# A change to a kernel

A Trainium2 kernel in raw Bass. Each change is traced through the code before it is run; then its result is given, and at the end why.

## The inputs

From the reference program:

~~~python
kernel_name = 'mk_gnn_resnorm_d4_gnn_r32_26a0b7'
~~~

The reference program's inputs, by name, type and shape:

~~~text
x: float32 [3125, 128]
src: int32 [100000]
dst: int32 [100000]
edge_attr_16: float32 [100000, 16]
edge_weight1: float32 [100000, 1]
L0_gnn_q_w0: float32 [128, 128]
L0_gnn_q_b0: float32 [128]
L0_gnn_k_w0: float32 [128, 128]
L0_gnn_k_b0: float32 [128]
L0_gnn_v_w0: float32 [128, 128]
L0_gnn_v_b0: float32 [128]
L0_gnn_s_w0: float32 [128, 128]
L0_gnn_s_b0: float32 [128]
L0_gnn_q_w1: float32 [128, 128]
L0_gnn_q_b1: float32 [128]
L0_gnn_k_w1: float32 [128, 128]
L0_gnn_k_b1: float32 [128]
L0_gnn_v_w1: float32 [128, 128]
L0_gnn_v_b1: float32 [128]
L0_gnn_s_w1: float32 [128, 128]
L0_gnn_s_b1: float32 [128]
L1_gnn_W: float32 [128, 256]
L1_gnn_b: float32 [128]
L2_gnn_W_enc: float32 [128, 128]
L2_gnn_b_enc: float32 [128]
L2_gnn_W_ee: float32 [16, 128]
L2_gnn_b_ee: float32 [128]
L2_gnn_eps: float32 [3]
L2_gnn_W1: float32 [3, 128, 128]
L2_gnn_b1: float32 [3, 128]
L2_gnn_bn_gamma: float32 [3, 128]
L2_gnn_bn_beta: float32 [3, 128]
L2_gnn_bn_mean: float32 [3, 128]
L2_gnn_bn_var: float32 [3, 128]
L2_gnn_W2: float32 [3, 128, 128]
L2_gnn_b2: float32 [3, 128]
L3_gnn_W: float32 [128, 128]
L3_gnn_b: float32 [128]
L3_gnn_a: float32 [256]
L3_gnn_ln_w: float32 [128]
L3_gnn_ln_b: float32 [128]
~~~

## The kernel

This version passes the check below. Parts that the changes do not touch are left out, as marked.

~~~python
from contextlib import ExitStack
import concourse.bass as bass
from concourse import mybir
F32 = mybir.dt.float32
I32 = mybir.dt.int32
BF, F16 = mybir.dt.bfloat16, mybir.dt.float16
ALU = mybir.AluOpType
ACT = mybir.ActivationFunctionType
AX_X = mybir.AxisListType.X
P = 128
N = 3125
E = 100000
D = 128
HEADS = 8
CH = D // HEADS
EA = 16
NT = -(-N // P)
NP = NT * P
NODES_P = N // NT
# ... lines 20 to 24 left out
W = D + HEADS
BIG = 1e37
LN_EPS = 1e-5
# ... lines 28 to 30 left out
PAIR = 2 * P
# ... lines 32 to 34 left out
PAIRS = -(-E // PAIR)
TB = -(-PAIRS // P)
IT = PAIRS + NWIN
# ... lines 38 to 45 left out
CT = -(-E // P)
CI = (CT + GROUPS - 1 + 7) // 8 * 8
CH2 = CI // 2
class Chain:
    def __init__(self, eng, sem):
        self.eng, self.sem, self.n = eng, sem, 0
    def __call__(self, ins):
        self.n += 1
        ins.then_inc(self.sem, 1)
        self.eng.wait_ge(self.sem, self.n)
def later(eng, sem, value):
    if not isinstance(value, int) or value > 0:
        eng.wait_ge(sem, value)
def build(nc, a, out):
    ctx = ExitStack()
    with ctx:
        def sb(name, cols, dt=F32, parts=P):
            return ctx.enter_context(nc.sbuf_tensor(name, [parts, cols], dt))
        def sem(name):
            return ctx.enter_context(nc.semaphore(name))
        def dram(name, shape, dt=F32):
            return nc.dram_tensor(name, shape, dt, kind="Internal").ap()
        ident, shift_in, shift_back, upper, ones = (sb(n, P) for n in ("ident", "shift_in", "shift_back", "upper", "ones"))
        x = sb("x", NT * D)
        skip = sb("skip", NT * D)
        x3 = x[:, :].rearrange("p (t d) -> p t d", d=D)
        skip3 = skip[:, :].rearrange("p (t d) -> p t d", d=D)
# ... lines 73 to 76 left out
        bias = sb("bias", 512)
        small = sb("small", 1200)
        psum = ctx.enter_context(nc.psum_tensor("psum", [P, 8 * 512], F32))
# ... lines 80 to 84 left out
        def fresh(ph, *names):
            count[0] += 1
            sems = [nc.alloc_semaphore(f"{n}_{count[0]}") for n in names]
            def retire():
                for s in sems:
                    nc.gpsimd.sem_clear(s)
                    nc.release_semaphore(s)
            ph.callback(retire)
            return sems
# ... lines 94 to 103 left out
        def area(off, cols):
            return big[:, off:off + cols]
# ... lines 106 to 115 left out
        link, first, first_neg, cont_neg = take(IT), take(IT), take(IT), take(IT + 2)
# ... lines 117 to 138 left out
        rows_of, in_all, before = (small[:, 740 + k * NT:740 + (k + 1) * NT] for k in range(3))
# ... lines 140 to 149 left out
                def _(pool):
                    link_ = Chain(pool, pool_step)
                    for m, base, cm, step in ((ident, 0, 1, -1), (shift_in, -1, -1, 1), (shift_back, 1, -1, 1)):
                        link_(nc.gpsimd.memset(m[:, :], 0.0))
                        link_(nc.gpsimd.affine_select(out=m[:, :], in_=m[:, :], compare_op=ALU.not_equal, fill=1.0, base=base, pattern=[[step, P]], channel_multiplier=cm))
                    link_(nc.gpsimd.memset(ones[:, :], 1.0))
                    link_(nc.gpsimd.affine_select(out=upper[:, :], in_=ones[:, :], compare_op=ALU.is_gt, fill=0.0, base=0, pattern=[[1, P]], channel_multiplier=-1))
                @block.vector
                def _(dve):
                    nc.vector.memset(x[96:P, :], 0.0)
        with ExitStack() as ph:
# ... lines 161 to 192 left out
            step, made, to_pe, from_pe, edges_in, loc_out = fresh(ph, "lat_step", "lat_made", "lat_to_pe", "lat_from_pe", "edges_in", "loc_out")
            with nc.Block() as block:
                @block.gpsimd
                def _(pool):
                    nc.gpsimd.iota(thr, pattern=[[WN, NWIN - 1]], base=WN, channel_multiplier=0, allow_small_or_imprecise_dtypes=True).then_inc(made, 1)
                    nc.gpsimd.iota(tau, pattern=[[P, TB]], base=0, channel_multiplier=1, allow_small_or_imprecise_dtypes=True).then_inc(made, 1)
                    nc.gpsimd.iota(iota_i, pattern=[[1, LP]], base=0, channel_multiplier=0, allow_small_or_imprecise_dtypes=True).then_inc(made, 1)
                    nc.gpsimd.iota(tp, pattern=[[1, NT]], base=0, channel_multiplier=NT, allow_small_or_imprecise_dtypes=True).then_inc(made, 1)
                    nc.gpsimd.iota(not_last, pattern=[[0, 1]], base=0, channel_multiplier=1, allow_small_or_imprecise_dtypes=True).then_inc(made, 1)
                @block.sync
                def _(sp):
                    sp.wait_ge(step, 3)
                    for n, tile in (("dst", dst_n), ("src", src_n)):
                        t = tile.bitcast(I32)
                        for b in range(TB):
                            rows = min(P, PAIRS - 1 - b * P)
# ... lines 209 to 211 left out
                    for b in range(TB):
                        lo, hi = max(b * P - 1, 0), min((b + 1) * P - 1, PAIRS - 1)
                        at = 1 if b == 0 else 0
# ... lines 215 to 267 left out
                def _(dve):
                    link_ = Chain(dve, step)
                    bc = lambda c: c.unsqueeze(2).to_broadcast([P, TB, PAIR])
# ... lines 271 to 369 left out
        with ExitStack() as ph:
# ... lines 371 to 375 left out
            CB = -(-CT // P)
# ... lines 377 to 385 left out
            DW = NP + 8
# ... lines 387 to 394 left out
            upto = here(CB * DW // 2).bitcast(BF)
            thirds = [(0, 512), (512, 1024), (1024, CI)]
            step, made, edges_in, to_pe, from_pe, to_act, from_act, zero_out = fresh(
                ph, "cnt_step", "cnt_made", "cnt_edges_in", "cnt_to_pe", "cnt_from_pe", "cnt_to_act", "cnt_from_act", "zero_out")
            with nc.Block() as block:
                @block.gpsimd
                def _(pool):
                    nc.gpsimd.iota(iota_c, pattern=[[1, CI]], base=0, channel_multiplier=0, allow_small_or_imprecise_dtypes=True).then_inc(made, 1)
                    nc.gpsimd.iota(t_col, pattern=[[P, CB]], base=0, channel_multiplier=1, allow_small_or_imprecise_dtypes=True).then_inc(made, 1)
                    nc.gpsimd.iota(g_row, pattern=[[125, CI]], base=0, channel_multiplier=0, allow_small_or_imprecise_dtypes=True).then_inc(made, 1)
                    nc.gpsimd.iota(gd, pattern=[[1, DW]], base=-5, channel_multiplier=0, allow_small_or_imprecise_dtypes=True).then_inc(made, 1)
                    nc.gpsimd.iota(node, pattern=[[1, NT]], base=0, channel_multiplier=NT, allow_small_or_imprecise_dtypes=True).then_inc(made, 1)
                    nc.gpsimd.iota(col_k[:, 0:1], pattern=[[0, 1]], base=0, channel_multiplier=1, allow_small_or_imprecise_dtypes=True).then_inc(made, 1)
                    nc.gpsimd.iota(hi_pick, pattern=[[1, NT]], base=0, channel_multiplier=0, allow_small_or_imprecise_dtypes=True).then_inc(made, 1)
                    nc.gpsimd.iota(lanes, pattern=[[1, P], [0, 8]], base=0, channel_multiplier=0, allow_small_or_imprecise_dtypes=True).then_inc(made, 1)
                @block.sync
                def _(sp):
                    sp.wait_ge(step, 3)
                    for n, tile in (("dst", d_int), ("src", s_int)):
                        for b in range(CB):
                            rows = min(P, CT - 1 - b * P)
# ... lines 416 to 421 left out
                def _(act):
                    for n, k in enumerate((3, 0, 1, 2)):
                        act.wait_ge(to_act, n + 1)
                        nc.scalar.copy(digit[k], digit_i[k]).then_inc(from_act, 1)
                    act.wait_ge(from_pe, 2)
                    for k, (lo, hi) in enumerate(thirds):
                        nc.scalar.copy(lo_c[:, lo:hi], bank[3 + k][:, 0:hi - lo]).then_inc(from_act, 1)
# ... lines 429 to 527 left out
        def conv_edges(layer, slot_in, loc_in, q_in):
            with ExitStack() as ph:
# ... lines 530 to 557 left out
                with nc.Block() as block:
# ... lines 559 to 618 left out
                    def _(pe):
# ... lines 620 to 641 left out
                        at = windows_of(0)
                        for i in range(2):
                            ask(0, i, at[i])
                        for t in range(BATCHES + BEHIND):
# ... lines 646 to 686 left out
                            if t % 2 == 0 and t + 2 < BATCHES:
                                at = windows_of(t + 2)
# ... lines 689 to 746 left out
        def conv_finish(layer):
            with ExitStack() as ph:
# ... lines 749 to 758 left out
                ms, tm, top, upto, total, gs, gm = (here(IT + 2)[0:HEADS, :] for _ in range(7))
# ... lines 760 to 768 left out
                cleared, step, hots_done, to_pe, from_pe, to_act, from_act, sums_done, added, deg_ready = fresh(
                    ph, "side_cleared", "fin_step", "side_hots", "fin_to_pe", "fin_from_pe", "fin_to_act", "fin_from_act", "sums_done", "added", "deg_ready")
                with nc.Block() as block:
                    @block.gpsimd
                    def _(pool):
                        for t in range(NT):
                            nc.gpsimd.indirect_dma_start(out=agg[:, t, :], out_offset=None, in_=item_tab,
                                                         in_offset=bass.IndirectOffsetOnAxis(ap=last_item[:, t:t + 1], axis=0)).then_inc(g_in[t // U], 16)
# ... lines 777 to 790 left out
                    def _(act):
                        act.wait_ge(to_act, 1)
                        nc.scalar.activation(gs[:, 0:IT], gs[:, 0:IT], ACT.Exp, scale=SCALE).then_inc(from_act, 1)
                        nc.scalar.activation(gm[:, 0:IT], gm[:, 0:IT], ACT.Exp, scale=SCALE).then_inc(from_act, 1)
                    @block.tensor
                    def _(pe):
# ... lines 797 to 808 left out
                        for r, (lo, hi) in enumerate(rounds):
                            pe.wait_ge(hots_done, TB * (r + 1))
                            later(pe, added, 4 * (r - 1))
                            for t in range(lo, hi):
                                at = bank[4 + 2 * (r % 2) + (t - lo) // 3][:, (t - lo) % 3 * (W + HEADS):((t - lo) % 3 + 1) * (W + HEADS)]
# ... lines 814 to 817 left out
                    def _(dve):
# ... lines 819 to 854 left out
                        last = IT - (TB - 1) * P
# ... lines 856 to 880 left out
        def node_math(body, roots):
            with ExitStack() as ph:
                step, to_act, from_act = fresh(ph, "math_step", "to_act", "from_act")
                asked = []
                with nc.Block() as block:
                    @block.vector
                    def _(dve):
                        link = Chain(dve, step)
                        def on_act(func):
                            def run(src, dst, **kw):
                                asked.append((func, src, dst, kw))
                                nc.vector.engine_nop().then_inc(to_act, 1)
                                dve.wait_ge(from_act, len(asked))
                            return run
                        body(link, on_act)
                    @block.scalar
                    def _(act):
                        for n, (func, src, dst, kw) in enumerate(roots):
                            act.wait_ge(to_act, n + 1)
                            nc.scalar.activation(dst, src, func, **kw).then_inc(from_act, 1)
                assert [(f, k) for f, _, _, k in asked] == [(f, k) for f, _, _, k in roots]
        QUADS = [(t, min(t + 4, NT)) for t in range(0, NT, 4)]
# ... lines 903 to 910 left out
        def conv_linear(layer, source, slot_in, loc_in, q_in, scale_of=None, joined=None):
# ... lines 912 to 914 left out
            last = len(QUADS)
            q_out = dma_sems("q_out0", "q_out1", "q_out2")
            with ExitStack() as ph:
                pads, cast, rest = fresh(ph, "q_pads", "q_cast", "q_rest")
                kv_in, qs_in, step, joined_done, tr_done, copied, mm_done, evac, tab_out = fresh(
# ... lines 920 to 922 left out
                with nc.Block() as block:
                    @block.gpsimd
                    def _(pool):
                        if layer == 0:
                            nc.gpsimd.memset(q3[P - 32:P, :], 0.0).then_inc(pads, 1)
                        pool.wait_ge(tab_out, 16 * len(QUADS))
                        for b in range(FIRST):
                            kv_rows(b, slot_in)
# ... lines 931 to 1002 left out
                    def _(dve):
                        link = Chain(dve, step)
                        def kv_out(q):
                            lo, hi = pairs[q]
                            dve.wait_ge(mm_done, q + 1)
                            nc.vector.tensor_tensor(kv_n3[:, lo:hi, :], bank[2 + q % 6][:, 0:(hi - lo) * 2 * D].rearrange("p (t d) -> p t d", d=2 * D),
                                                    bias[:, 0:2 * D].unsqueeze(1).to_broadcast([P, hi - lo, 2 * D]), ALU.add).then_inc(evac, 1)
# ... lines 1010 to 1022 left out
                        def four_out(q, g, dst, at):
                            lo, hi = QUADS[g]
                            dve.wait_ge(mm_done, q + 1)
                            nc.vector.tensor_tensor(dst[:, lo:hi, :], bank[2 + q % 6][:, 0:(hi - lo) * D].rearrange("p (t d) -> p t d", d=D),
                                                    bias[:, at:at + D].unsqueeze(1).to_broadcast([P, hi - lo, D]), ALU.add).then_inc(evac, 1)
                        for n in range(last + 2):
                            if n < last:
                                four_out(many + n, n, q_n3, 2 * D)
                            for k in (1, 2):
                                g = n - k
                                if 0 <= g < last:
                                    lo, hi = QUADS[g]
                                    dve.wait_ge(cast, casts_at(k - 1, g))
                                    nc.vector.tensor_tensor(q_n3[:, lo:hi, :], q_n3[:, lo:hi, :], thirds_of[g % 3][:, 0:hi - lo, k - 1, :], ALU.subtract).then_inc(rest, 1)
                        for g in range(last):
                            four_out(many + last + g, g, skip3, 3 * D)
        R, EARLY = 9, 8
        counts = [area(k * NP, NP) for k in range(R)]
        def count_rows(v, cin):
            at = NT + v if v < 5 else v - 5
            nc.gpsimd.indirect_dma_start(out=counts[v % R], out_offset=None, in_=snap_tab,
                                         in_offset=bass.IndirectOffsetOnAxis(ap=own_at[:, at:at + 1], axis=0)).then_inc(cin[v % R], 16)
        def norm_linear(loads, joined, work3, scale_of=None, h_table=False, counts_to=None):
            mean, var, inv, root = (col25[:, k * NT:(k + 1) * NT] for k in range(4))
            last = len(QUADS)
            with ExitStack() as ph:
                w_in, step, centre, squared, varied, rooted, normed, tr_done, copied, mm_done, evac, h_ready, tab_out = fresh(
                    ph, "w_in", "norm_step", "centre", "squared", "varied", "rooted", "normed", "tr_done", "copied", "mm_done", "evac", "h_ready", "tab_out")
                turned = [stages[:, k * 512:(k + 1) * 512] for k in range(2)]
                with nc.Block() as block:
                    @block.gpsimd
                    def _(pool):
                        for v in range(EARLY if counts_to else 0):
                            count_rows(v, counts_to)
                    @block.sync
                    def _(sp):
                        for dst, src in loads:
                            sp.dma_start(dst, src).then_inc(w_in, 16)
                        later(sp, w_in, 16 * len(loads))
                        if h_table:
                            for g, (lo, hi) in enumerate(QUADS):
                                sp.wait_ge(h_ready, g + 1)
                                sp.dma_start(table(h_tab)[:, lo:hi, :], h_plus3[:, lo:hi, :]).then_inc(tab_out, 16)
                            sp.wait_ge(tab_out, 16 * len(QUADS))
                    @block.scalar
                    def _(act):
                        for n in range(last + 1):
                            if n > 0:
                                lo, hi = QUADS[n - 1]
                                act.wait_ge(varied, n)
                                nc.scalar.activation(root[:, lo:hi], var[:, lo:hi], ACT.Sqrt).then_inc(rooted, 1)
                            if n < last:
                                lo, hi = QUADS[n]
                                act.wait_ge(centre, n + 1)
                                for t in range(lo, hi):
                                    nc.scalar.activation(x3[:, t, :], work3[:, t, :], ACT.Square, bias=mean[:, t:t + 1], accum_out=var[:, t:t + 1]).then_inc(squared, 1)
                            if n > 0:
# ... lines 1080 to 1082 left out
                                nc.scalar.copy(turned[(n - 1) % 2][:, 0:(hi - lo) * D], bank[(n - 1) % 2][:, 0:(hi - lo) * D]).then_inc(copied, 1)
# ... lines 1084 to 1099 left out
                    def _(dve):
                        link = Chain(dve, step)
                        def centred(g):
# ... lines 1103 to 1106 left out
                        def spread_of(g):
                            lo, hi = QUADS[g]
                            dve.wait_ge(squared, hi)
                            nc.vector.tensor_scalar(var[:, lo:hi], var[:, lo:hi], 1.0 / D, LN_EPS, ALU.mult, ALU.add).then_inc(varied, 1)
                        def scaled(g):
                            lo, hi = QUADS[g]
                            dve.wait_ge(rooted, g + 1)
                            link(nc.vector.reciprocal(inv[:, lo:hi], root[:, lo:hi]))
                            for t in range(lo, hi):
                                nc.vector.tensor_scalar(x3[:, t, :], work3[:, t, :], mean[:, t:t + 1], inv[:, t:t + 1], ALU.add, ALU.mult).then_inc(normed, 1)
                        def product_out(g):
# ... lines 1118 to 1121 left out
                            nc.vector.tensor_tensor(skip3[:, lo:hi, :], bank[2 + g % 6][:, 0:(hi - lo) * D].rearrange("p (t d) -> p t d", d=D),
                                                    bias[:, 0:D].unsqueeze(1).to_broadcast([P, hi - lo, D]), ALU.add).then_inc(evac, 1)
                            if h_table:
                                dve.wait_ge(evac, g + 1)
                                nc.vector.tensor_tensor(h_plus3[:, lo:hi, :], skip3[:, lo:hi, :], b_edge.unsqueeze(1).to_broadcast([P, hi - lo, D]), ALU.add).then_inc(h_ready, 1)
# ... lines 1127 to 1168 left out
        agg_in = dma_sems(*[f"agg_in{g}" for g in range(len(QUADS))])
        def gine_edges(layer):
            with ExitStack() as ph:
# ... lines 1172 to 1181 left out
                with nc.Block() as block:
                    @block.gpsimd
                    def _(pool):
                        for j in range(UNITS):
                            later(pool, z_done, j - RING + 1)
                            for k in range(UNIT):
                                nc.gpsimd.indirect_dma_start(
                                    out=got[j % RING][:, k * D:(k + 1) * D], out_offset=None, in_=h_tab,
                                    in_offset=bass.IndirectOffsetOnAxis(ap=src_nat[:, UNIT * j + k:UNIT * j + k + 1], axis=0)).then_inc(edge_in[j % RING], 16)
                    @block.sync
                    def _(sp):
                        for j in range(UNITS):
                            sp.wait_ge(row_done, j + 1)
                            sp.dma_start(run_rows[:, UNIT * j * D:UNIT * (j + 1) * D], rows_out[j % ROWS]).then_inc(run_out[j % ROWS], 16)
                        for k in range(ROWS):
                            sp.wait_ge(run_out[k], 16 * (of_row(k) + (UNITS - 1 - k) // ROWS + 1))
                    @block.scalar
                    def _(act):
                        def rows(j):
                            act.wait_ge(run_done, j + 1)
                            later(act, run_out[j % ROWS], 16 * (of_row(j % ROWS) + j // ROWS))
                            nc.scalar.copy(rows_out[j % ROWS].rearrange("p (t f) -> p f t", f=D), sums_ft[j % DEEP].rearrange("p (f t) -> p f t", t=UNIT)).then_inc(row_done, 1)
                        for j in range(UNITS + 2):
                            if j < UNITS:
                                act.wait_ge(tr_done, j + 1)
                                later(act, mm_done, j - DEEP + 1)
                                nc.scalar.copy(ea_T[j % DEEP], bank[6 + j % 2][:, 0:P]).then_inc(copied, 1)
                                later(act, run_done, j - DEEP + 1)
                                nc.scalar.copy(inner_x[j % DEEP].rearrange("p (f t) -> p f t", t=UNIT), inner[:, UNIT * j:UNIT * (j + 1)].unsqueeze(1).to_broadcast([P, D, UNIT])).then_inc(spread, 1)
# ... lines 1211 to 1213 left out
                    def _(pe):
                        def turn(j):
                            later(pe, copied, j - 1)
                            nc.tensor.transpose(bank[6 + j % 2][:, 0:P], ea_nat[:, j * P:(j + 1) * P], ident[:, :]).then_inc(tr_done, 1)
# ... lines 1218 to 1234 left out
                    def _(dve):
# ... lines 1236 to 1247 left out
                        if layer == 0:
                            link = Chain(dve, before_step)
                            nc.vector.tensor_reduce(in_all[:, 0:1], edges_of, AX_X, ALU.add).then_inc(totalled, 1)
# ... lines 1251 to 1258 left out
                        for j in range(UNITS + 1):
# ... lines 1260 to 1266 left out
                            if j < UNITS:
                                dve.wait_ge(z_done, j + 1)
                                nc.vector.scalar_tensor_tensor(by_feature(msg[j % DEEP]), by_feature(msg[j % DEEP]), 0.0,
                                                               weight_nat[:, UNIT * j:UNIT * (j + 1)].unsqueeze(1).to_broadcast([P, D, UNIT]), ALU.max, ALU.mult).then_inc(m_done, 1)
# ... lines 1271 to 1275 left out
        def gine_nodes(layer):
            with ExitStack() as ph:
                w_in, step, tails_T, summed, carry_mm, carry_ready, norm_step, root, z_ready, z_done, copied, m1_done, y_done, m2_done, biased, h_ready, tab_out = fresh(
# ... lines 1279 to 1282 left out
                scale, shift = bnc[:, 0:1], bnc[:, 1:2]
# ... lines 1284 to 1287 left out
                with nc.Block() as block:
                    @block.sync
                    def _(sp):
                        sp.dma_start(w1, a["L2_W1"][layer]).then_inc(w_in, 16)
                        sp.dma_start(w2, a["L2_W2"][layer]).then_inc(w_in, 16)
                        sp.dma_start(bias[:, 0:D], a["L2_b2"][layer:layer + 1, :].to_broadcast([P, D])).then_inc(w_in, 16)
                        if layer < 2:
                            for g, (lo, hi) in enumerate(QUADS):
                                sp.wait_ge(h_ready, g + 1)
                                sp.dma_start(table(h_tab)[:, lo:hi, :], h_plus3[:, lo:hi, :]).then_inc(tab_out, 16)
                            sp.wait_ge(tab_out, 16 * len(QUADS))
                    @block.gpsimd
                    def _(pool):
                        for t in range(NT):
                            nc.gpsimd.indirect_dma_start(out=agg_d[:, t, :], out_offset=None, in_=run_tab,
                                                         in_offset=bass.IndirectOffsetOnAxis(ap=last_idx[:, t:t + 1], axis=0)).then_inc(agg_in[t // 4], 16)
                    @block.vector
                    def _(dve):
                        link = Chain(dve, step)
                        nc.vector.memset(tails[:, 0:1], 0.0)
                        nc.vector.tensor_scalar(bnc[:, 2:3], pick(3), LN_EPS, None, ALU.add).then_inc(norm_step, 1)
# ... lines 1309 to 1311 left out
                        nc.vector.tensor_tensor_scan(c_t, cont_row[:, :], tails[:, 0:P], 0.0, ALU.mult, ALU.add).then_inc(summed, 1)
# ... lines 1313 to 1318 left out
                        nc.vector.scalar_tensor_tensor(shift, bnc[:, 4:5], scale, pick(1), ALU.mult, ALU.add).then_inc(norm_step, 1)
                        dve.wait_ge(w_in, 48)
                        def own(g):
                            lo, hi = QUADS[g]
                            dve.wait_ge(agg_in[g], 16 * (hi - lo) * (layer + 1))
                            nc.vector.scalar_tensor_tensor(z_work3[:, lo:hi, :], skip3[:, lo:hi, :], epsb[:, 3:4], agg_d[:, lo:hi, :], ALU.mult, ALU.add).then_inc(z_ready, 1)
                        own(0)
                        for g, (lo, hi) in enumerate(QUADS):
                            if g + 1 < len(QUADS):
                                own(g + 1)
                            dve.wait_ge(m2_done, g + 1)
                            nc.vector.tensor_tensor(skip3[:, lo:hi, :], bank[4 + g % 2][:, 0:(hi - lo) * D].rearrange("p (t d) -> p t d", d=D),
                                                    bias[:, 0:D].unsqueeze(1).to_broadcast([P, hi - lo, D]), ALU.add).then_inc(biased, 1)
                            dve.wait_ge(biased, g + 1)
                            if layer < 2:
                                nc.vector.scalar_tensor_tensor(h_plus3[:, lo:hi, :], skip3[:, lo:hi, :], 0.0, b_edge.unsqueeze(1).to_broadcast([P, hi - lo, D]), ALU.max, ALU.add).then_inc(h_ready, 1)
                    @block.scalar
                    def _(act):
                        act.wait_ge(norm_step, 1)
                        nc.scalar.activation(bnc[:, 3:4], bnc[:, 2:3], ACT.Sqrt).then_inc(root, 1)
                        act.wait_ge(norm_step, 2)
                        for g, (lo, hi) in enumerate(QUADS):
# ... lines 1341 to 1343 left out
                            nc.scalar.copy(z_T[g % 2][:, 0:n], bank[g % 2][:, 0:n]).then_inc(copied, 1)
                            act.wait_ge(m1_done, g + 1)
                            later(act, m2_done, g - 1)
                            nc.scalar.activation(y_T[g % 2][:, 0:n], bank[2 + g % 2][:, 0:n], ACT.Relu, bias=shift, scale=scale).then_inc(y_done, 1)
                        for g, (lo, hi) in enumerate(QUADS):
                            act.wait_ge(h_ready if layer < 2 else biased, g + 1)
                            nc.scalar.activation(skip[:, lo * D:hi * D], skip[:, lo * D:hi * D], ACT.Relu)
                    @block.tensor
                    def _(pe):
                        nc.tensor.transpose(bank[6][:, 0:P], run[:, (RUN - 1) * D:RUN * D], ident[:, :]).then_inc(tails_T, 1)
                        pe.wait_ge(w_in, 48)
                        pe.wait_ge(summed, 1)
                        nc.tensor.matmul(bank[7][:, 0:D], c_t, w1, start=True, stop=True).then_inc(carry_mm, 1)
                        pe.wait_ge(carry_ready, 1)
                        def turn(g):
                            lo, hi = QUADS[g]
                            pe.wait_ge(z_ready, g + 1)
                            later(pe, copied, g - 1)
                            for t in range(lo, hi):
                                ins_ = nc.tensor.transpose(bank[g % 2][:, (t - lo) * P:(t - lo + 1) * P], z_work3[:, t, :], ident[:, :])
                            ins_.then_inc(z_done, 1)
                        for g, (lo, hi) in enumerate(QUADS):
# ... lines 1366 to 1378 left out
        def shares(link):
            link(nc.vector.tensor_scalar(den, agg[:, :, D:], 1e-30, None, ALU.max))
            link(nc.vector.reciprocal(den, den))
        def node_sums(link, lo, hi, work3):
            body = agg[:, lo:hi, 0:D].rearrange("p t (h c) -> p t h c", h=HEADS)
            link(nc.vector.tensor_tensor(body, body, den[:, lo:hi, :].unsqueeze(3).to_broadcast([P, hi - lo, HEADS, CH]), ALU.mult))
            link(nc.vector.tensor_tensor(work3[:, lo:hi, :], agg[:, lo:hi, 0:D], skip3[:, lo:hi, :], ALU.add))
# ... lines 1386 to 1389 left out
            else:
                conv_linear(1, work, conv_in, loc_in, q_in, shares, node_sums)
            conv_edges(c, conv_in, loc_in, q_in)
            if c == 0:
                conv_finish(0)
        conv_finish(1)
        norm_linear([(wgt[:, 0:D], a["L1_WT"][0:D, :]), (wgt[:, D:2 * D], a["L1_WT"][D:2 * D, :]), (bias[:, 0:D], a["L1_b"].to_broadcast([P, D]))],
                    node_sums, work3, shares, counts_to=mean_in)
        NPF = NP
        steep, flat, *e_buf = (area((R + k) * NPF, NPF) for k in range(4))
        tailoff = (R + 4) * NPF
# ... lines 1401 to 1406 stand in the diff
                if not attention:
                    idx_in, we_in = dma_sems("idx_in", "we_in")
                cleared, step, to_pe, from_pe = fresh(ph, "cleared", "gine_prep", "to_pe", "from_pe")
                zero = small[0:1, 900:900 + D]
                with nc.Block() as block:
                    @block.gpsimd
                    def _(pool):
                        for v in range(EARLY, NT + 5):
                            later(pool, mm_done, v - R + 1)
                            count_rows(v, cin)
                    @block.sync
                    def _(sp):
                        if not attention:
                            sp.wait_ge(cleared, 5)
                            for tile, flat_ in ((dst_nat, a["dst"]), (src_nat, a["src"]), (weight_nat, a["edge_weight"])):
                                for to, of in natural_parts(tile, flat_, 1):
                                    sp.dma_start(to, of).then_inc(idx_in, 16)
                            sp.dma_start(b_edge, a["L2_b_ee"].to_broadcast([P, D])).then_inc(we_in, 16)
# ... lines 1425 to 1428 left out
                            sp.dma_start(bias[:, 0:D], a["L2_b_enc"].to_broadcast([P, D])).then_inc(we_in, 16)
                            sp.dma_start(bn[:, :], a["L2_bn"]).then_inc(we_in, 16)
                            sp.dma_start(epsb[:, 0:3], a["L2_eps"].to_broadcast([P, 3])).then_inc(we_in, 16)
                            sp.wait_ge(we_in, 16 * 14)
                    @block.vector
                    def _(dve):
                        link = Chain(dve, step)
# ... lines 1436 to 1454 left out
                        def runs():
# ... lines 1456 to 1460 left out
                            link(nc.vector.tensor_reduce(colB[:, 2:3], vn1_nat, AX_X, ALU.add))
# ... lines 1462 to 1475 left out
                        def degrees():
                            link(nc.vector.tensor_scalar(inv_deg, deg, 1.0, None, ALU.max))
                            link(nc.vector.reciprocal(inv_deg, inv_deg))
                        between = {} if attention else {4: compared, 8: linked, 12: runs, 14: spread_out, 18: rows_back, 20: degrees}
                        if not attention:
                            clear()
                        def smaller(n):
                            later(dve, own_ready, n - 1)
                            nc.vector.scalar_tensor_tensor(e_buf[n % 2], steep, s2_gap[:, n:n + 1], flat, ALU.add, ALU.min).then_inc(least, 1)
                        if attention:
                            smaller(0)
                        for n in range(NT):
                            own, upto = counts[n % R], counts[(n + 5) % R]
                            if attention and n + 1 < NT:
                                smaller(n + 1)
# ... lines 1491 to 1506 stand in the diff
                            for n in range(NT):
                                act.wait_ge(least, n + 1)
                                nc.scalar.activation(e_buf[n % 2], e_buf[n % 2], ACT.Exp, bias=s2_flat[:, n:n + 1]).then_inc(e_ready, 1)
                    @block.tensor
                    def _(pe):
# ... lines 1512 to 1517 stand in the diff
                            if attention:
                                continue
                            if n == 4:
                                pe.wait_ge(to_pe, 1)
                                nc.tensor.matmul(bank[7][:, 0:1], shift_in[:, :], vn1_nat[:, J - 1:J], start=True, stop=True).then_inc(from_pe, 1)
                            if n == 8:
                                pe.wait_ge(to_pe, 2)
                                nc.tensor.matmul(bank[7][:, 1:2], shift_back[:, :], same_nat[:, 0:1], start=True, stop=True)
                                nc.tensor.matmul(bank[7][:, 2:3], shift_in[:, :], fs_nat[:, J - 1:J], start=True, stop=True).then_inc(from_pe, 1)
                            if n == 12:
                                pe.wait_ge(to_pe, 3)
                                for k in range(2):
                                    ins_ = nc.tensor.matmul(bank[7][:, (k + 1) * P:(k + 2) * P], srows[:, k * P:(k + 1) * P], ident[:, :], start=True, stop=True)
                                ins_.then_inc(from_pe, 1)
        agg_T = area(0, NPF)
        BANKS = -(-NP // 512)
        def turn_back(per_tile, after, attributes=False):
            with ExitStack() as ph:
                lifted, turned, joined, cleared, node_ids = fresh(ph, "lifted", "turned", "joined", "ea_cleared", "node_ids")
                with nc.Block() as block:
                    @block.gpsimd
                    def _(pool):
                        if attributes:
                            nc.gpsimd.memset(ea_nat[96:P, JTAIL * EA:], 0.0).then_inc(cleared, 1)
                            pool.wait_ge(cleared, 1)
                            nc.gpsimd.iota(takes, pattern=[[1, NT], [NT, P]], base=1, channel_multiplier=0, allow_small_or_imprecise_dtypes=True).then_inc(node_ids, 1)
                            pool.wait_ge(node_ids, 1)
                    @block.sync
                    def _(sp):
                        if attributes:
                            (to0, of0), (to1, of1), (to2, of2) = natural_parts(ea_nat, a["edge_attr"].rearrange("e c -> (e c)"), EA)
                            sp.dma_start(to0[0:96], of0[0:96]).then_inc(ea_in, 16)
                            sp.wait_ge(cleared, 1)
                            sp.dma_start(to0[96:112], of0[96:112]).then_inc(ea_in, 16)
                            sp.dma_start(to1, of1).then_inc(ea_in, 16)
                            sp.dma_start(to2, of2).then_inc(ea_in, 16)
                    @block.scalar
                    def _(act):
                        for k in range(0, BANKS, 2):
                            at = slice(512 * k, min(512 * (k + 1), NP))
                            nc.scalar.copy(agg_T[:, at], psum[:, at]).then_inc(lifted, 1)
                    @block.tensor
                    def _(pe):
                        pe.wait_ge(lifted, BANKS)
                        for t in range(NT):
                            per_tile(psum[:, t * D:(t + 1) * D], agg_T[:, t::NT]).then_inc(turned, 1)
                    @block.vector
                    def _(dve):
                        for k in range(1, BANKS, 2):
                            at = slice(512 * k, min(512 * (k + 1), NP))
                            nc.vector.tensor_copy(agg_T[:, at], psum[:, at]).then_inc(lifted, 1)
                        for t in range(NT):
                            dve.wait_ge(turned, min(4 * (t // 4) + 4, NT))
                            after(t).then_inc(joined, 1)
                        dve.wait_ge(joined, NT)
        by_src(x, False, mean_in)
        turn_back(lambda to, of: nc.tensor.matmul(to, of, wgt[:, D:2 * D], start=True, stop=True),
                  lambda t: nc.vector.scalar_tensor_tensor(skip3[:, t, :], psum[:, t * D:(t + 1) * D], inv_deg[:, t:t + 1], skip3[:, t, :], ALU.mult, ALU.add), attributes=True)
# ... lines 1576 to 1581 left out
        norm_linear([(wgt[:, 0:D], a["L3_WT"]), (bias[:, 0:D], a["L3_b"].to_broadcast([P, D])),
                                (a12[:, 0:D], a["L3_a"][:, 0:D].to_broadcast([P, D])), (a12[:, D:], a["L3_a"][:, D:].to_broadcast([P, D])),
                                (lnwb[:, 0:D], a["L3_ln_w"].to_broadcast([P, D])), (lnwb[:, D:], a["L3_ln_b"].to_broadcast([P, D]))], plus_x, work3, counts_to=gat_in)
        hh = area(8 * NPF, NPF)
        hh3 = hh.rearrange("p (t d) -> p t d", d=D)
        g_flat = area(0, NPF)
        with ExitStack() as ph:
            step, s_ready, s1_out, s1_in = fresh(ph, "gat_step", "s_ready", "s1_out", "s1_in")
            with nc.Block() as block:
                @block.sync
                def _(sp):
                    sp.wait_ge(s_ready, 1)
                    sp.dma_start(s1_tab.rearrange("a (p t) -> (a p) t", t=NT), s12[:, 0:NT]).then_inc(s1_out, 16)
                    sp.wait_ge(s1_out, 16)
                    sp.dma_start(flat, s1_tab.to_broadcast([P, NP])).then_inc(s1_in, 16)
                @block.vector
                def _(dve):
                    link = Chain(dve, step)
                    for k in range(2):
                        link(nc.vector.tensor_tensor(hh3, skip3, a12[:, k * D:(k + 1) * D].unsqueeze(1).to_broadcast([P, NT, D]), ALU.mult))
                        link(nc.vector.tensor_reduce(s12[:, k * NT:(k + 1) * NT], hh3, AX_X, ALU.add))
                        if k == 0:
                            nc.vector.engine_nop().then_inc(s_ready, 1)
                    link(nc.vector.tensor_scalar(s2_gap, s12[:, NT:], -0.8, None, ALU.mult))
                    link(nc.vector.tensor_scalar(s2_flat, s12[:, NT:], -0.2, None, ALU.mult))
                    dve.wait_ge(s1_in, 16)
# ... lines 1608 to 1648 stand in the diff
    a = {"x": c(i["x"]), "src": c(i["src"]), "dst": c(i["dst"]), "edge_attr": c(i["edge_attr_16"]), "edge_weight": c(np.asarray(i["edge_weight1"]).reshape(-1))}
    for n in "qkvs":
        for l in range(2):
            a[f"L0_{n}_w{l}"] = c(i[f"L0_gnn_{n}_w{l}"])
            a[f"L0_{n}_b{l}"] = c(np.asarray(i[f"L0_gnn_{n}_b{l}"]).reshape(1, -1))
    a["L1_WT"] = c(np.asarray(i["L1_gnn_W"]).T)
    a["L1_b"] = c(np.asarray(i["L1_gnn_b"]).reshape(1, -1))
    for n in ("W_enc", "W_ee", "W1", "W2", "b2"):
        a[f"L2_{n}"] = c(i[f"L2_gnn_{n}"])
    for n in ("b_enc", "b_ee", "eps"):
        a[f"L2_{n}"] = c(np.asarray(i[f"L2_gnn_{n}"]).reshape(1, -1))
    a["L2_bn"] = c(np.concatenate([np.asarray(i[f"L2_gnn_{n}"]).T for n in ("bn_gamma", "bn_beta", "bn_mean", "bn_var", "b1")], axis=1))
# ... lines 1661 to 1676 left out
~~~

## The check

Each version is built for the chip and then run in the instruction-level simulator with its race detector on. The run must end, and the outputs must be finite and agree with the reference within bounds. A version can fail by a data race, a semaphore race, a deadlock, NaN or inf, wrong values, a read of memory that it has not written, or a refusal by the build. The simulator fills memory that was never written with NaN and refuses most reads of bytes that still belong to an earlier tile. The race detector takes semaphore waits and drains, with what follows from them, as order. Queue order serves between TensorE's matmuls and transposes, except in the row-tile case below; on another engine it does not order a compute instruction's write after an earlier compute instruction's read, whatever the distance. It also counts as data races, when nothing orders them, two engines on one PSUM bank and 32-partition quadrant, reads included; two matmuls from different row tiles of one tiling mode into one bank and quadrant; and two Pool instructions in which different Q7 cores both read or both write the same 16 partitions, the cores being counted from each operand's start partition. A wait on an engine's compute instruction covers its earlier compute instructions. Most reads of SBUF or PSUM bytes last written under another tensor's name are refused, padding included.

## Change 1, to the kernel above

~~~diff
--- before.py
+++ after.py
@@ -1401,6 +1401,7 @@
         a12, s12, lnwb = (area(tailoff + o_, n_) for o_, n_ in ((0, 2 * D), (256, 2 * NT), (440, 2 * D)))
         s2_gap, s2_flat = small[:, 32:32 + NT], small[:, 64:64 + NT]
         inv_deg = s12[:, 0:NT]
+        PIECES = [(0, 1024), (1024, 2048), (2048, 2560), (2560, 3072), (3072, NP)]
         def by_src(feat, attention, cin):
             with ExitStack() as ph:
                 diff, own_ready, mm_done, e_ready, least = fresh(ph, "diff", "own_ready", "mm_done", "e_ready", "least")
@@ -1491,16 +1492,22 @@
                             if n < 5:
                                 dve.wait_ge(cin[n], 16)
                             dve.wait_ge(cin[(n + 5) % R], 16 * ((n + 5) // R + 1))
-                            if attention:
+                            if attention and n < NT - 1:
                                 nc.vector.tensor_tensor(own, upto, own, ALU.subtract).then_inc(diff, 1)
                                 dve.wait_ge(e_ready, n + 1)
                                 dve.wait_ge(diff, n + 1)
                                 nc.vector.scalar_tensor_tensor(own, e_buf[n % 2], 3e38, own, ALU.min, ALU.mult).then_inc(own_ready, 1)
+                            elif attention:
+                                dve.wait_ge(e_ready, n + 1)
+                                for k, (lo, hi) in enumerate(PIECES):
+                                    nc.vector.tensor_tensor(own[:, lo:hi], upto[:, lo:hi], own[:, lo:hi], ALU.subtract).then_inc(diff, 1)
+                                    dve.wait_ge(diff, n + k + 1)
+                                    nc.vector.scalar_tensor_tensor(own[:, lo:hi], e_buf[n % 2][:, lo:hi], 3e38, own[:, lo:hi], ALU.min, ALU.mult).then_inc(own_ready, 1)
                             else:
                                 nc.vector.scalar_tensor_tensor(own, upto, 1.0, own, ALU.mult, ALU.subtract, accum_out=edges_of[:, n:n + 1]).then_inc(diff, 1)
                             if n in between:
                                 between[n]()
-                        dve.wait_ge(own_ready if attention else diff, NT)
+                        dve.wait_ge(own_ready if attention else diff, NT - 1 + len(PIECES) if attention else NT)
                     @block.scalar
                     def _(act):
                         if attention:
@@ -1512,6 +1519,8 @@
                         for n in range(NT):
                             pe.wait_ge(own_ready if attention else diff, n + 1)
                             for lo in range(0, NP, 512):
+                                if attention and n == NT - 1:
+                                    pe.wait_ge(own_ready, n + 1 + [lo < hi for _, hi in PIECES].index(True))
                                 ins_ = nc.tensor.matmul(psum[:, lo:min(lo + 512, NP)], feat[:, n * D:(n + 1) * D], counts[n % R][:, lo:min(lo + 512, NP)],
                                                         start=n == 0, stop=True, skip_group_check=True)
                             ins_.then_inc(mm_done, 1)
@@ -1608,41 +1617,113 @@
                     link(nc.vector.tensor_scalar(steep, flat, -1.0, None, ALU.mult))
                     link(nc.vector.tensor_scalar(flat, flat, -0.2, None, ALU.mult))
         by_src(skip, True, gat_in)
-        turn_back(lambda to, of: nc.tensor.transpose(to, of, ident[:, :]),
-                  lambda t: nc.vector.tensor_reduce(small[:, 100 + t:101 + t], psum[:, t * D:(t + 1) * D], AX_X, ALU.add))
-        def gat_nodes(link, on_act):
-            ln_mean, ln_var, ln_inv, ln_tmp = (small[:, 100 + k * NT:100 + (k + 1) * NT] for k in range(4))
-            bc = lambda c: c.unsqueeze(2).to_broadcast([P, NT, D])
-            row = lambda r: r.unsqueeze(1).to_broadcast([P, NT, D])
-            def norm(src, dst, scratch, sqrt, summed=False):
-                if not summed:
-                    link(nc.vector.tensor_reduce(ln_mean, src, AX_X, ALU.add))
-                link(nc.vector.tensor_scalar(ln_mean, ln_mean, 1.0 / D, None, ALU.mult))
-                link(nc.vector.tensor_tensor(dst, src, bc(ln_mean), ALU.subtract))
-                link(nc.vector.tensor_tensor(scratch, dst, dst, ALU.mult))
-                link(nc.vector.tensor_reduce(ln_var, scratch, AX_X, ALU.add))
-                link(nc.vector.tensor_scalar(ln_var, ln_var, 1.0 / D, LN_EPS, ALU.mult, ALU.add))
-                sqrt(ln_var, ln_tmp)
-                link(nc.vector.reciprocal(ln_inv, ln_tmp))
-                link(nc.vector.tensor_tensor(dst, dst, bc(ln_inv), ALU.mult))
-            norm(psum[:, 0:NP].rearrange("p (t d) -> p t d", d=D), skip3, hh3, on_act(ACT.Sqrt), True)
-            link(nc.vector.tensor_tensor(skip3, skip3, row(lnwb[:, 0:D]), ALU.mult))
-            link(nc.vector.tensor_tensor(skip3, skip3, row(lnwb[:, D:]), ALU.add))
-            link(nc.vector.tensor_scalar(hh, skip[:, :], 0.0, None, ALU.min))
-            on_act(ACT.Exp)(hh, g_flat)
-            link(nc.vector.tensor_scalar(skip[:, :], skip[:, :], 0.0, -1.0, ALU.max, ALU.add))
-            link(nc.vector.tensor_tensor(skip[:, :], skip[:, :], g_flat, ALU.add))
-            link(nc.vector.tensor_tensor(hh3, skip3, x3, ALU.add))
-            norm(hh3, x3, skip3, on_act(ACT.Sqrt))
-        lv, lt = small[:, 100 + NT:100 + 2 * NT], small[:, 100 + 3 * NT:100 + 4 * NT]
-        node_math(gat_nodes, [(ACT.Sqrt, lv, lt, {}), (ACT.Exp, hh, g_flat, {}), (ACT.Sqrt, lv, lt, {})])
-        out_done = sem("out_done")
-        with nc.Block() as block:
-            @block.sync
-            def _(sp):
-                sp.dma_start(out.rearrange("(p t) d -> p (t d)", t=NT)[0:96, :], x[0:96, :]).then_inc(out_done, 16)
-                sp.dma_start(out.rearrange("(p t) d -> p (t d)", t=NT)[96:NODES_P, :], x[96:NODES_P, :]).then_inc(out_done, 16)
-                sp.wait_ge(out_done, 32)
+        elu_in, elu_out, grown = area(NPF, NPF), area(2 * NPF, NPF), area(3 * NPF, NPF)
+        elu_out3, grown3, elu_in3 = (t.rearrange("p (t d) -> p t d", d=D) for t in (elu_out, grown, elu_in))
+        aside = area(4 * NPF, 2 * D)
+        centre_w, centre_lnw = area(4 * NPF + 256, D), area(4 * NPF + 512, D)
+        var1, inv1, var2, inv2, off2, mean2 = (small[:, 100 + k * NT:100 + (k + 1) * NT] for k in range(6))
+        lnw_row, lnb_row = lnwb[:, 0:D], lnwb[:, D:]
+        ACT_SQUARES = [t for t in range(NT) if t % 2 == 0]
+        ACT_SCALES = [t for t in range(NT) if t % 4 == 3]
+        with ExitStack() as ph:
+            step, lifted, weights, centred, squared_a, squared_v, vared, rooted, weighted, least, grew, summed, squared2, vared2, rooted2, off_ready, scaled_a, scaled_v, out_done = fresh(
+                ph, "final_step", "lifted", "final_weights", "centred", "squares_by_act", "squares_by_dve", "vared", "rooted", "weighted", "least", "grew", "summed",
+                "squared2", "vared2", "rooted2", "off_ready", "scaled_by_act", "scaled_by_dve", "out_done")
+            with nc.Block() as block:
+                @block.sync
+                def _(sp):
+                    rows = out.rearrange("(p t) d -> p t d", t=NT)
+                    for g, (lo, hi) in enumerate(QUADS):
+                        sp.wait_ge(scaled_v, sum(t < hi and t not in ACT_SCALES for t in range(NT)))
+                        later(sp, scaled_a, sum(t < hi for t in ACT_SCALES))
+                        sp.dma_start(rows[:, lo:hi, :], x3[0:NODES_P, lo:hi, :]).then_inc(out_done, 16)
+                    sp.wait_ge(out_done, 16 * len(QUADS))
+                @block.scalar
+                def _(act):
+                    for k in range(0, BANKS, 2):
+                        at = slice(512 * k, min(512 * (k + 1), NP))
+                        nc.scalar.copy(agg_T[:, at], psum[:, at]).then_inc(lifted, 1)
+                    for t in ACT_SQUARES:
+                        act.wait_ge(centred, t + 1)
+                        nc.scalar.activation(aside[:, 0:D], psum[:, t * D:(t + 1) * D], ACT.Square, accum_out=var1[:, t:t + 1]).then_inc(squared_a, 1)
+                    act.wait_ge(vared, 1)
+                    nc.scalar.activation(inv1, var1, ACT.Sqrt).then_inc(rooted, 1)
+                    for g in range(len(QUADS) + 1):
+                        if g < len(QUADS):
+                            lo, hi = QUADS[g]
+                            act.wait_ge(least, g + 1)
+                            nc.scalar.activation(elu_out[:, lo * D:hi * D], elu_in[:, lo * D:hi * D], ACT.Exp).then_inc(grew, 1)
+                        if g > 0:
+                            lo, hi = QUADS[g - 1]
+                            act.wait_ge(summed, g)
+                            for t in range(lo, hi):
+                                nc.scalar.activation(aside[:, 0:D], grown3[:, t, :], ACT.Square, bias=mean2[:, t:t + 1], accum_out=var2[:, t:t + 1]).then_inc(squared2, 1)
+                    act.wait_ge(vared2, 1)
+                    nc.scalar.activation(inv2, var2, ACT.Sqrt).then_inc(rooted2, 1)
+                    act.wait_ge(off_ready, 1)
+                    for t in ACT_SCALES:
+                        nc.scalar.activation(x3[:, t, :], grown3[:, t, :], ACT.Identity, bias=off2[:, t:t + 1], scale=inv2[:, t:t + 1]).then_inc(scaled_a, 1)
+                @block.tensor
+                def _(pe):
+                    pe.wait_ge(lifted, BANKS)
+                    pe.wait_ge(weights, 2)
+                    for t in range(NT):
+                        nc.tensor.matmul(psum[:, t * D:(t + 1) * D], agg_T[:, t::NT], centre_w, start=True, stop=True).then_inc(centred, 1)
+                    for t in range(NT):
+                        if t % 4 == 0:
+                            last = min(t + 4, NT)
+                            pe.wait_ge(squared_a, sum(k < last for k in ACT_SQUARES))
+                            later(pe, squared_v, sum(k < last and k not in ACT_SQUARES for k in range(NT)))
+                        nc.tensor.matmul(psum[:, t * D:(t + 1) * D], agg_T[:, t::NT], centre_lnw, start=True, stop=True).then_inc(weighted, 1)
+                @block.vector
+                def _(dve):
+                    link = Chain(dve, step)
+                    for k in range(1, BANKS, 2):
+                        at = slice(512 * k, min(512 * (k + 1), NP))
+                        nc.vector.tensor_copy(agg_T[:, at], psum[:, at]).then_inc(lifted, 1)
+                    nc.vector.tensor_scalar(centre_w, ident[:, :], -1.0 / D, None, ALU.add).then_inc(weights, 1)
+                    dve.wait_ge(weights, 1)
+                    nc.vector.tensor_tensor(centre_lnw, centre_w, lnw_row, ALU.mult).then_inc(weights, 1)
+                    count_v = 0
+                    for t in range(NT):
+                        if t in ACT_SQUARES:
+                            continue
+                        dve.wait_ge(centred, t + 1)
+                        nc.vector.scalar_tensor_tensor(aside[:, D:], psum[:, t * D:(t + 1) * D], 1.0, psum[:, t * D:(t + 1) * D], ALU.mult, ALU.mult, accum_out=var1[:, t:t + 1]).then_inc(squared_v, 1)
+                        count_v += 1
+                        dve.wait_ge(squared_v, count_v)
+                    dve.wait_ge(squared_a, len(ACT_SQUARES))
+                    nc.vector.tensor_scalar(var1, var1, 1.0 / D, LN_EPS, ALU.mult, ALU.add).then_inc(vared, 1)
+                    dve.wait_ge(rooted, 1)
+                    link(nc.vector.reciprocal(inv1, inv1))
+                    for g in range(len(QUADS) + 1):
+                        if g < len(QUADS):
+                            lo, hi = QUADS[g]
+                            for t in range(lo, hi):
+                                dve.wait_ge(weighted, t + 1)
+                                ins_ = nc.vector.scalar_tensor_tensor(skip3[:, t, :], psum[:, t * D:(t + 1) * D], inv1[:, t:t + 1], lnb_row, ALU.mult, ALU.add)
+                                if t < hi - 1:
+                                    ins_.then_inc(step, 1)
+                                    link.n += 1
+                            link(ins_)
+                            nc.vector.tensor_scalar(elu_in[:, lo * D:hi * D], skip[:, lo * D:hi * D], 0.0, None, ALU.min).then_inc(least, 1)
+                        if g > 0:
+                            lo, hi = QUADS[g - 1]
+                            at = slice(lo * D, hi * D)
+                            dve.wait_ge(grew, g)
+                            link(nc.vector.scalar_tensor_tensor(grown[:, at], elu_out[:, at], -1.0, skip[:, at], ALU.add, ALU.max))
+                            link(nc.vector.tensor_tensor(grown[:, at], grown[:, at], x[:, at], ALU.add))
+                            link(nc.vector.tensor_reduce(mean2[:, lo:hi], grown3[:, lo:hi, :], AX_X, ALU.add))
+                            nc.vector.tensor_scalar(mean2[:, lo:hi], mean2[:, lo:hi], -1.0 / D, None, ALU.mult).then_inc(summed, 1)
+                    dve.wait_ge(squared2, NT)
+                    nc.vector.tensor_scalar(var2, var2, 1.0 / D, LN_EPS, ALU.mult, ALU.add).then_inc(vared2, 1)
+                    dve.wait_ge(rooted2, 1)
+                    dve.wait_ge(summed, len(QUADS))
+                    link(nc.vector.reciprocal(inv2, inv2))
+                    nc.vector.tensor_tensor(off2, mean2, inv2, ALU.mult).then_inc(off_ready, 1)
+                    for t in range(NT):
+                        if t not in ACT_SCALES:
+                            nc.vector.tensor_scalar(x3[:, t, :], grown3[:, t, :], mean2[:, t:t + 1], inv2[:, t:t + 1], ALU.add, ALU.mult).then_inc(scaled_v, 1)
 def layout(i):
     import numpy as np
     c = np.ascontiguousarray
~~~

### Trace

1. The diff, hunk by hunk.
 - Hunk 1 adds `PIECES`, five column ranges of NP = 25·128 = 3200.
 - Hunk 2 splits the last trip (n = 24) of the attention path on the Vector engine. It touches `counts`, `e_buf`, `diff` and `own_ready`.
 - Hunk 3 adds waits on `own_ready` before the last matmuls on TensorE.
 - Hunk 4 replaces `turn_back`, `gat_nodes`, `node_math` and the output block by one block. It touches all seven used PSUM banks, `small[:, 100:250]`, `big` up to 4·3200+640 and at `lnwb`, `x`, `skip`, `grown` and 19 semaphores.

2. Pieces: do the counts of `diff` and `own_ready` match? For n = 0..23 each rises once, to 24. At n = 24, piece k raises `diff` to 25+k and `dve.wait_ge(diff, n + k + 1)` asks 25+k. `own_ready` then reaches 25..29. The closing wait is NT - 1 + 5 = 29. The counts agree.

3. Does TensorE read only finished pieces? For lo = 0, 512, 1024, 1536, 2048, 2560, 3072 the index is 0, 0, 1, 1, 2, 3, 4, so the waits are 25, 25, 26, 26, 27, 28, 29. Each 512-wide slice (the last is 128 wide) lies inside its piece. `own` is `counts[6]` and `upto` is `counts[29 % 9 = 2]`, which are separate buffers. The `e_ready` wait of 25 precedes the first multiply. These two hunks hold.

4. Is the new arithmetic the same? `by_src` leaves feature by node in PSUM, and it is copied to `agg_T`. `agg_T[:, t::NT]` as stationary operand times (ident - 1/D) gives the node rows minus their mean. `centre_lnw` scales column j by lnw[j], and `inv1` and `lnb_row` complete the norm. For s > 0, max(exp(0)-1, s) = s. For s < 0, exp(s)-1 is at least s. So `ALU.max` gives the ELU. Then `x` is added, and mean2 = -sum/D serves as bias for Square and as the added scalar. off2 = mean2·inv2 fits the Identity form. The algebra holds.

5. Areas: `agg_T` takes 0..3200, `elu_in`, `elu_out` and `grown` reach 12800, and the scratch and weights take 12800..13440. `lnwb` starts at 13·3200+440 = 42040, so it is not overwritten. `aside` columns 0:128 belong to ScalarE and 128:256 to the Vector engine. `small[:, 100:250]` lies past `s2_flat`, which ends at 89. Each of the six vectors is written before its reader's wait.

6. Lifting: ScalarE copies banks 0, 2, 4, 6 and the Vector engine copies 1, 3, 5. `pe.wait_ge(lifted, BANKS)` asks 7 = 4+3, so no matmul overwrites an uncopied bank. `weights` reaches 2 before TensorE needs it. Both close.

7. Now the first matmul pass. Tile t occupies 512 bytes per partition at `psum[:, t * D:(t + 1) * D]`, so tiles 0-3 share bank 0, tiles 4-7 bank 1, and tile 24 sits alone in bank 6. TensorE runs
 `for t in range(NT): nc.tensor.matmul(psum[...], ..., centre_w, ...).then_inc(centred, 1)`
 with no wait between tiles. ScalarE does `act.wait_ge(centred, t + 1)` and reads tile t. At t = 0 the wait is met by the first matmul alone. Does anything hold the matmul of tile 1, in bank 0 and on all four quadrants, until that read ends? TensorE's next wait on `squared_a` comes only in the second pass. Nothing orders them. The Trainium skill (PSUM) states that a TensorE write and a ScalarE read in one bank and quadrant collide even at disjoint columns. This is a bank conflict. The removed `turn_back` waited `min(4 * (t // 4) + 4, NT)`, a whole bank, before its Vector read.

8. Middle trip: t = 12 waits for 13 and reads bank 3, while matmuls 13, 14 and 15 write bank 3. Last trip: t = 24 waits for 25 and is the bank's only tile, so it is clean against the first pass. The fault recurs in banks 0 to 5.

9. ScalarE against the Vector engine: ScalarE reads tiles 0 and 2, the Vector engine reads tiles 1 and 3, all in bank 0. The Vector engine waits only on `centred` and its own `squared_v`; ScalarE waits only on `centred`. Neither waits on the other, so this pair is a second conflict, reads included.

10. Second pass: at t = 0 TensorE waits `squared_a` ≥ 2 and `squared_v` ≥ 2, which covers the readers of bank 0. But the Vector engine then uses `dve.wait_ge(weighted, t + 1)` and reads tile 0 while tile 1 may be being written. In principle that is the same conflict. The interposed `dve.wait_ge(rooted, 1)` delays the Vector engine, yet it orders nothing of this pass.

11. Operand legality: the Vector square takes `psum[:, t * D:(t + 1) * D]` as both tensor inputs. The Trainium skill (PSUM) says a Vector instruction may take one tensor input from PSUM, and that a second is read as zeros with no error. On the chip, odd entries of `var1` would be wrong. Whether the builder refuses it is not shown. It is a second fault that could surface earlier, as a refusal.

12. Do the waits finish? In `out` order, quad 0 needs `scaled_v` 3 and `scaled_a` 1. The totals are 19 and 6. `link.n` counts the non-final increments of a quad, so `Chain` waits on the right totals. The quads give `grew` and `summed` seven each. `squared2` reaches 25. No cycle appears.

13. Ranking: the unordered accesses of steps 7 and 9 stand on every schedule, beginning at tile 0. The double PSUM operand is either a refusal or wrong values, and the printed lines do not show a refusal. The forecast is a data race on a PSUM bank, first between the `centred` matmuls and the squares that read the same bank.

Verdict before the run: it fails with a data race (chance of passing: 4 in 100).

### Result

The version was refused by the build.

~~~text
AssertionError: scalar_tensor_tensor: in0 and in1 cannot both be in PSUM; an instruction reads at most one non-scalar input from PSUM (copy one to SBUF first)
  line 1755, in kernel: build(nc, aps, out)
  line 1678, in build: @block.vector
  line 1692, in _: nc.vector.scalar_tensor_tensor(aside[:, D:], psum[:, t * D:(t + 1) * D], 1.0, psum[:, t * D:(t + 1) * D], ALU.mult, ALU.mult, accum_out=var1[:, t:t + 1]).then_inc(squared_v, 1)
~~~

## Trying a fix

Step 11 found this fault: the message's in0 and in1 are the two `psum[:, t * D:(t + 1) * D]` operands of the Vector square. A repair can bring one tile into SBUF first. Steps 7, 9 and 10 stand behind the refusal, so whole-bank waits and a split of the squares by bank are added too.

~~~diff
--- before.py
+++ after.py
@@ -1624,5 +1624,5 @@
         var1, inv1, var2, inv2, off2, mean2 = (small[:, 100 + k * NT:100 + (k + 1) * NT] for k in range(6))
         lnw_row, lnb_row = lnwb[:, 0:D], lnwb[:, D:]
-        ACT_SQUARES = [t for t in range(NT) if t % 2 == 0]
+        ACT_SQUARES = [t for t in range(NT) if t // 4 % 2 == 0]
         ACT_SCALES = [t for t in range(NT) if t % 4 == 3]
         with ExitStack() as ph:
@@ -1645,5 +1645,5 @@
                         nc.scalar.copy(agg_T[:, at], psum[:, at]).then_inc(lifted, 1)
                     for t in ACT_SQUARES:
-                        act.wait_ge(centred, t + 1)
+                        act.wait_ge(centred, min(4 * (t // 4) + 4, NT))
                         nc.scalar.activation(aside[:, 0:D], psum[:, t * D:(t + 1) * D], ACT.Square, accum_out=var1[:, t:t + 1]).then_inc(squared_a, 1)
                     act.wait_ge(vared, 1)
@@ -1689,6 +1689,7 @@
                         if t in ACT_SQUARES:
                             continue
-                        dve.wait_ge(centred, t + 1)
-                        nc.vector.scalar_tensor_tensor(aside[:, D:], psum[:, t * D:(t + 1) * D], 1.0, psum[:, t * D:(t + 1) * D], ALU.mult, ALU.mult, accum_out=var1[:, t:t + 1]).then_inc(squared_v, 1)
+                        dve.wait_ge(centred, min(4 * (t // 4) + 4, NT))
+                        link(nc.vector.tensor_copy(aside[:, D:], psum[:, t * D:(t + 1) * D]))
+                        nc.vector.scalar_tensor_tensor(aside[:, D:], aside[:, D:], 1.0, aside[:, D:], ALU.mult, ALU.mult, accum_out=var1[:, t:t + 1]).then_inc(squared_v, 1)
                         count_v += 1
                         dve.wait_ge(squared_v, count_v)
@@ -1701,5 +1702,5 @@
                             lo, hi = QUADS[g]
                             for t in range(lo, hi):
-                                dve.wait_ge(weighted, t + 1)
+                                dve.wait_ge(weighted, hi)
                                 ins_ = nc.vector.scalar_tensor_tensor(skip3[:, t, :], psum[:, t * D:(t + 1) * D], inv1[:, t:t + 1], lnb_row, ALU.mult, ALU.add)
                                 if t < hi - 1:
~~~

The copy has one PSUM input and the square reads only SBUF; `link` and `squared_v` order both uses of `aside[:, D:]`. ScalarE squares the 13 tiles of banks 0, 2, 4 and 6, the Vector engine the 12 of banks 1, 3 and 5, each after its bank is full. The second pass counts by the same list, and each quad now waits for `hi`. The remaining risk is ScalarE rewriting `aside[:, 0:D]` with no wait between its writes. Chance of passing: 76 in 100.

The patched version failed with a data race.

~~~text
RaceCondition: Single-core race (core 0)
WRITE(big) without proper synchronization with prior op WRITE(big) which is Activation instruction #3146, but this WRITE is only synchronized with Activation instructions through #3145.
Prior Instruction I-71938 : ACT Activation wait:S[centred_53]>=4 out=[dt.float32@big_set+12800:[[43400, 128], [1, 128]], dt.float32@small_set+100:[[1200, 128], [1, 1]]] in=[dt.float32@psum_set:[[4096, 128], [1, 128]], 0, 1, 0] func=ActivationFunctionType.Square  update:S[squares_by_act_53]++1
Current Instruction I-71940 : ACT Activation wait:S[centred_53]>=4 out=[dt.float32@big_set+12800:[[43400, 128], [1, 128]], dt.float32@small_set+101:[[1200, 128], [1, 1]]] in=[dt.float32@psum_set+128:[[4096, 128], [1, 128]], 0, 1, 0] func=ActivationFunctionType.Square  update:S[squares_by_act_53]++1
~~~

### A second try, on top of the first

The first fault is gone: the build accepts the copy, and a fault that the refusal hid now shows. Both printed instructions are ScalarE squares behind `centred` at 4, tiles 0 and 1. The `small` outputs differ, 100 and 101, but both write `big` from 12800, 128 columns, which is `aside[:, 0:D]` at 4·3200. `act.wait_ge(centred, ...)` counts TensorE only, so nothing orders the second write after the first. Change 1 set this off by giving every square one scratch row. The second group, with `grown3` as input, has the same slip. A repair can give each square its own columns or wait for the previous square. `elu_out3[:, t, :]` is idle until the Exps, and `elu_in3[:, t, :]` is spent once `summed` passes, so separate columns need no new count.

~~~diff
--- before.py
+++ after.py
@@ -1646,5 +1646,5 @@
                     for t in ACT_SQUARES:
                         act.wait_ge(centred, min(4 * (t // 4) + 4, NT))
-                        nc.scalar.activation(aside[:, 0:D], psum[:, t * D:(t + 1) * D], ACT.Square, accum_out=var1[:, t:t + 1]).then_inc(squared_a, 1)
+                        nc.scalar.activation(elu_out3[:, t, :], psum[:, t * D:(t + 1) * D], ACT.Square, accum_out=var1[:, t:t + 1]).then_inc(squared_a, 1)
                     act.wait_ge(vared, 1)
                     nc.scalar.activation(inv1, var1, ACT.Sqrt).then_inc(rooted, 1)
@@ -1658,5 +1658,5 @@
                             act.wait_ge(summed, g)
                             for t in range(lo, hi):
-                                nc.scalar.activation(aside[:, 0:D], grown3[:, t, :], ACT.Square, bias=mean2[:, t:t + 1], accum_out=var2[:, t:t + 1]).then_inc(squared2, 1)
+                                nc.scalar.activation(elu_in3[:, t, :], grown3[:, t, :], ACT.Square, bias=mean2[:, t:t + 1], accum_out=var2[:, t:t + 1]).then_inc(squared2, 1)
                     act.wait_ge(vared2, 1)
                     nc.scalar.activation(inv2, var2, ACT.Sqrt).then_inc(rooted2, 1)
~~~

No two squares of a group now share columns. The Exps rewrite `elu_out` only after `vared`, which follows all 13 ScalarE squares through `squared_a`. A quad's squares rewrite `elu_in` only after `summed`, which the Vector engine raises after waiting on `grew` for that quad's Exp. No area grows and no count changes. What remains is a further unordered pair or a wrong value later in the block, which the race stopped short of showing. Chance of passing: 88 in 100.

The patched version passed the check.

The run confirms that the patched version passes the check; it was not run on a chip. The two patches together cure both faults. No printed line reads the ScalarE scratch row, so the second patch changes no output value; it removes only the unordered writes that the check reports. The bank-wise split and whole-bank waits were not tested alone. They give up the overlap of tile squares with later matmuls in a bank. The Vector copy belongs to the repair of the refusal. "giving every square one scratch row" is false: Vector squares used `aside[:, D:]`, ordered by `squared_v`. `aside[:, 0:D]` is left idle.

## Why change 1 failed

The builder's limit decides the refusal: a `scalar_tensor_tensor` may take one non-scalar input from PSUM, as the Trainium skill's PSUM page also states for VectorE. Before the change, `norm` first wrote the centred rows to `skip3` in SBUF and squared those.

The race has another rule: two writes of the same bytes by ScalarE need a wait or an explicit drain between them, even into scratch that nobody reads. The squares of the removed `norm` were Vector instructions, each behind `link`.

On a chip. The build refuses this version, so no program exists and nothing reaches a chip.

The trace in hindsight. Step 11 found the instruction, cited the rule and named a refusal as possible, but left it open with "Whether the builder refuses it is not shown". Step 13 then ranked the PSUM races first. The check builds each version before it simulates it and lists a refusal among the failures. A documented operand limit broken by printed static operands should have been ranked first, though the assertion text was not visible beforehand.

Step 5 gave `aside` columns 0:128 to ScalarE without asking what orders its own repeated writes there, and the first try's run raised exactly that race.

The conflicts of steps 7, 9 and 10 are likely by the stated rule on one bank and quadrant, but no run showed them. The patched version has none of them: squares are split by bank and both engines wait for whole banks. Step 7's "The removed `turn_back`" is loose: the call is removed, and the function remains in use after `by_src(x, False, mean_in)`.

To carry over. When a change lets a VectorE instruction with two tensor inputs read PSUM, count the tensor inputs of that one instruction that lie in PSUM. Rank a breach of the one-input limit, which the builder asserts for `scalar_tensor_tensor`, ahead of any race, since the build comes before the simulation. Then check that repeated writes to one scratch area are ordered or go to separate columns, even on one engine and even if nothing reads them.
